# A change to a kernel

A Trainium2 kernel in Tile. Each change is traced through the code before it is run; then its result is given, and at the end why.

## The inputs

From the reference program:

~~~python
kernel_name = 'mk_prb_d1_jaxref_r4_9d34b8'
_drawn_inputs = setup_inputs
def setup_inputs(seed: int=0):
    np.random.seed(seed)
    _w = jnp.asarray
    def _L0_attn_setup():
        import jax, jax.numpy as jnp
        import numpy as np
        B, L, C, H, W = (4, 1024, 256, 16, 128)
        D = C // H
        STRIDE = W // 2
        def _local_attention(x, w_qkv, b_qkv, w_out, b_out):
            b, l, c = x.shape
            pad = -l % W
            x = jnp.pad(x, ((0, 0), (0, pad), (0, 0)))
            lp = l + pad
            qkv = (x @ w_qkv + b_qkv).reshape(b, lp, 3, H, D).transpose(2, 0, 3, 1, 4)
            q, k, v = (qkv[0], qkv[1], qkv[2])
            nw = (lp - W) // STRIDE + 1
            idx = jnp.arange(nw)[:, None] * STRIDE + jnp.arange(W)[None, :]
            qw = q[:, :, idx, :]
            kw = k[:, :, idx, :]
            vw = v[:, :, idx, :]
            scores = jnp.einsum('bhnqd,bhnkd->bhnqk', qw, kw) / jnp.sqrt(jnp.float32(D))
            probs = jax.nn.softmax(scores, axis=-1)
            ow = jnp.einsum('bhnqk,bhnkd->bhnqd', probs, vw)
            o = ow.transpose(0, 2, 3, 1, 4).reshape(b, nw * W, c)
            o = o @ w_out + b_out
            return o[:, :l, :]
        key = jax.random.key(seed)
        k0, k1, k2 = jax.random.split(key, 3)
        s = 0.02
        return {'x': jax.random.normal(k0, (B, L, C), jnp.float32), 'w_qkv': jax.random.normal(k1, (C, 3 * C), jnp.float32) * s, 'b_qkv': jnp.zeros((3 * C,), jnp.float32), 'w_out': jax.random.normal(k2, (C, C), jnp.float32) * s, 'b_out': jnp.zeros((C,), jnp.float32)}
    _L0_attn_in = _L0_attn_setup()
    def _L0_ffn_setup():
        import jax, jax.numpy as jnp
        import numpy as np
        TOP_K = 2
        key = jax.random.key(seed)
        k1, k2, k3, k4 = jax.random.split(key, 4)
        B, T, D, H, E = (2, 512, 256, 512, 8)
        x = jax.random.normal(k1, (B, T, D), dtype=jnp.float32)
        w12 = jax.random.normal(k2, (E, 2 * H, D), dtype=jnp.float32) * D ** (-0.5)
        w3 = jax.random.normal(k3, (E, D, H), dtype=jnp.float32) * H ** (-0.5)
        gate_w = jax.random.normal(k4, (E, D), dtype=jnp.float32) * D ** (-0.5)
        return {'x': x, 'w12': w12, 'w3': w3, 'gate_w': gate_w}
    _L0_ffn_in = _L0_ffn_setup()
    _d = {'L0_attn_x': _L0_attn_in['x'], 'L0_attn_w_qkv': _L0_attn_in['w_qkv'], 'L0_attn_b_qkv': _L0_attn_in['b_qkv'], 'L0_attn_w_out': _L0_attn_in['w_out'], 'L0_attn_b_out': _L0_attn_in['b_out'], 'L0_ffn_w12': _L0_ffn_in['w12'], 'L0_ffn_w3': _L0_ffn_in['w3'], 'L0_ffn_gate_w': _L0_ffn_in['gate_w']}
    _x0 = _d['L0_attn_x']
    _d['L0_attn_x'] = jax.random.normal(jax.random.fold_in(jax.random.key(seed), 1), (8, 512, 256), dtype=_x0.dtype)
    del _x0
    return _d
def setup_inputs(seed=0):
    import zlib
    import numpy as np
    out = dict(_drawn_inputs(seed))
    spreads = {'L0_attn_b_qkv': (0.0, 0.285), 'L0_attn_b_out': (0.0, 0.1)}
    factors = {'L0_attn_w_qkv': 7.014}
    for name, (base, spread) in spreads.items():
        noise = np.random.default_rng([zlib.crc32(name.encode()), seed]).standard_normal(out[name].shape)
        drawn = base * np.exp(spread * noise) if base else spread * noise
        out[name] = jnp.asarray(drawn.astype(out[name].dtype))
    for name, factor in factors.items():
        out[name] = (out[name] * factor).astype(out[name].dtype)
    return out
~~~

## The kernel

This version passes the check below.

~~~python
from contextlib import ExitStack
import concourse.bass as bass
import concourse.tile as tile
from concourse import mybir
from concourse.masks import make_identity
from concourse._compat import with_exitstack
F32 = mybir.dt.float32
I32 = mybir.dt.int32
AF = mybir.ActivationFunctionType
ALU = mybir.AluOpType
AX = mybir.AxisListType
PSUM = bass.MemoryType.PSUM
DRAM = bass.MemoryType.DRAM
PE = mybir.EngineType.PE
SP = mybir.EngineType.SP
P = 128
B, L, C = 8, 512, 256
HEADS, D = 16, 16
W, STRIDE = 128, 64
NWIN = L // W
LQ = (NWIN - 1) * STRIDE + W
E, FF = 8, 512
KC = C // P
FC = FF // P
NT = L // P
HP = 32
NJ = P // HP
NG = HEADS // NJ
ND = NG // 2
VW = 18
NPAIR = HEADS // 2
VBUFS = 2
EPS = 1e-5
MASKED = -1e38
TT = B * NT
SLOTS = 2 * TT + E - 1
W3AT = KC * 2 * FF
EW = W3AT + FC * C
ROW = C + 4
GROUPS = ((0, 2), (2, 5), (5, 8))
TG = 3 * NT
SCAN = 8
REGION = B * L + P
SPARE = E * REGION
BEYOND = 1e6
FIRST, SECOND = (-(-(2 * b * L - E * (P - 1)) // P) for _, b in GROUPS[:2])
EARLY = 8
TILE_US = 5.5
REST = 1
@with_exitstack
def tile_attn_moe_block(
    ctx: ExitStack,
    tc: tile.TileContext,
    x: bass.AP,
    w_qk: bass.AP,
    b_qk: bass.AP,
    w_v: bass.AP,
    b_v: bass.AP,
    w_out: bass.AP,
    b_out: bass.AP,
    w12t: bass.AP,
    w3t: bass.AP,
    gate_wt: bass.AP,
    out: bass.AP,
):
    nc = tc.nc
    const = ctx.enter_context(tc.tile_pool(name="const", bufs=1))
    res = ctx.enter_context(tc.tile_pool(name="res", bufs=1))
    small = ctx.enter_context(tc.tile_pool(name="small", bufs=2))
    k5 = ctx.enter_context(tc.tile_pool(name="k5", bufs=4))
    we = ctx.enter_context(tc.tile_pool(name="we", bufs=3))
    k2 = ctx.enter_context(tc.tile_pool(name="k2", bufs=12))
    k1 = ctx.enter_context(tc.tile_pool(name="k1", bufs=12))
    ps_s = ctx.enter_context(tc.tile_pool(name="ps_s", bufs=4, space=PSUM))
    ps_h = ctx.enter_context(tc.tile_pool(name="ps_h", bufs=2, space=PSUM))
    ps_m = ctx.enter_context(tc.tile_pool(name="ps_m", bufs=1, space=PSUM))
    ps_t = ctx.enter_context(tc.tile_pool(name="ps_t", bufs=1, space=PSUM))
    dram = ctx.enter_context(tc.tile_pool(name="dram", bufs=1, space=DRAM))
    xg = dram.tile([SPARE + P, ROW], F32, name="xg")
    sums = out.rearrange("b l c -> (b l) c")
    row_all = res.tile([P, TT, ROW], F32, name="row_all")
    xnT = [res.tile([P, KC, L], F32, tag=f"xnT{b}", name=f"xnT{b}") for b in range(B)]
    def load(b, t0, t1):
        nc.sync.dma_start(
            out=row_all[:, b * NT + t0 : b * NT + t1, :C],
            in_=x[b, t0 * P : t1 * P].rearrange("(t p) c -> p t c", p=P),
        )
    for b in range(2):
        for t in range(0, NT, 2):
            load(b, t, t + 2)
    wqk_in = we.tile([P, EW], F32, tag="we", name="wqk_in")[:, : KC * 2 * NG * P]
    nc.sync.dma_start(
        out=wqk_in.rearrange("p (k m) -> p k m", k=KC),
        in_=w_qk.rearrange("(k p) s g m -> p k (s g m)", p=P),
    )
    for b in range(2, B):
        load(b, 0, NT)
    wv_in = k5.tile([P, KC, HEADS, VW], F32, tag="k5", name="wv_in")
    nc.sync.dma_start(
        out=wv_in.rearrange("p k h d -> p k (h d)"),
        in_=w_v.rearrange("(k p) m -> p k m", p=P),
    )
    eps = const.tile([P, 1], F32, name="eps")
    nc.gpsimd.memset(eps, EPS)
    gw = const.tile([P, KC, P], F32, name="gw")
    nc.gpsimd.memset(gw, 0.0)
    nc.scalar.dma_start(
        out=gw[:, :, :E], in_=gate_wt.rearrange("(k p) e -> p k e", p=P)
    )
    bqk = const.tile([P, 2 * NG], F32, name="bqk")
    nc.scalar.dma_start(out=bqk, in_=b_qk)
    bv_in = k5.tile([P, HEADS * VW], F32, tag="k5", name="bv_in")
    nc.sync.dma_start(out=bv_in, in_=b_v.partition_broadcast(P))
    wo = const.tile([P, KC, C], F32, name="wo")
    for c in range(NG):
        nc.sync.dma_start(
            out=wo[c * HP : (c + 1) * HP],
            in_=w_out.rearrange("(c k r) m -> c r k m", c=NG, k=KC)[c],
        )
    bo = const.tile([P, C], F32, name="bo")
    nc.sync.dma_start(out=bo, in_=b_out.partition_broadcast(P))
    added = [
        nc.sync.dma_start(
            out=sums.rearrange("(p r) c -> p (r c)", p=P),
            in_=x.rearrange("b (q r) c -> (b q) (r c)", q=P // B),
        )
    ]
    ident = const.tile([P, P], F32, name="ident")
    make_identity(nc, ident)
    nc.gpsimd.iota(
        row_all[:, :, C : C + 1].bitcast(I32),
        pattern=[[P, TT], [0, 1]],
        base=0,
        channel_multiplier=1,
    )
    order = const.tile([P, E], F32, name="order")
    for e in range(E):
        nc.gpsimd.memset(order[:, e : e + 1], float(e - E))
    region = const.tile([P, E], F32, name="region")
    for e in range(E):
        nc.gpsimd.memset(region[:, e : e + 1], float(e * REGION))
    afteri = const.tile([P, E], I32, name="afteri")
    nc.gpsimd.iota(afteri, pattern=[[REGION, E]], base=0, channel_multiplier=1)
    after = const.tile([P, E], F32, name="after")
    nc.gpsimd.tensor_copy(after, afteri)
    ones = const.tile([P, P], F32, name="ones")
    nc.gpsimd.memset(ones, 1.0)
    earlier = const.tile([P, P], F32, name="earlier")
    nc.gpsimd.affine_select(
        out=earlier,
        in_=ones,
        compare_op=ALU.is_gt,
        fill=0.0,
        base=0,
        pattern=[[1, P]],
        channel_multiplier=-1,
    )
    none = const.tile([P, E, ROW], F32, name="none")
    nc.vector.memset(none, 0.0)
    nc.gpsimd.iota(
        none[:, 0, C : C + 1].bitcast(I32), pattern=[[0, 1]], base=0, channel_multiplier=1
    )
    nc.scalar.dma_start(out=xg[SPARE:], in_=none[:, 0, :])
    pairi = const.tile([P, 2], I32, name="pairi")
    nc.gpsimd.iota(pairi, pattern=[[P, 2]], base=0, channel_multiplier=1)
    pair = const.tile([P, 2], F32, name="pair")
    nc.gpsimd.tensor_copy(pair, pairi)
    placei = k2.tile([P, P], I32, tag="k2", name="placei")
    nc.gpsimd.iota(placei, pattern=[[1, P]], base=1, channel_multiplier=0)
    places = const.tile([P, P], F32, name="places")
    nc.gpsimd.tensor_copy(places, placei)
    counti = const.tile([P, SLOTS], I32, name="counti")
    nc.gpsimd.iota(counti, pattern=[[1, SLOTS]], base=0, channel_multiplier=0)
    count = const.tile([P, SLOTS], F32, name="count")
    nc.gpsimd.tensor_copy(count, counti)
    scan = []
    for i in range(2):
        t = const.tile([P, SCAN + 1 + TG, E], F32, tag=f"scan{i}", name=f"scan{i}")
        nc.gpsimd.memset(t[:, : SCAN + 1, :], 0.0)
        scan.append(t)
    tiles = []
    shift = const.tile([P, E], F32, name="shift")
    nc.gpsimd.memset(shift, BEYOND)
    for i in range(2):
        t = const.tile([P, E + E], F32, tag=f"tiles{i}", name=f"tiles{i}")
        nc.gpsimd.memset(t[:, :E], 0.0)
        tiles.append(t)
    mpads = []
    for i in range(2):
        mpad = const.tile([P, NG, P], F32, tag=f"mpad{i}", name=f"mpad{i}")
        nc.gpsimd.memset(mpad, 0.0)
        mpads.append(mpad)
    vs = []
    for i in range(VBUFS):
        v = const.tile([P, NPAIR, 2 * HP], F32, tag=f"v{i}", name=f"v{i}")
        nc.gpsimd.memset(v, 0.0)
        vs.append(v)
    half = const.tile([P, 2 * HP], F32, name="half")
    nc.gpsimd.memset(half, 0.0)
    nc.gpsimd.memset(half[:, :D], 1.0)
    nc.gpsimd.memset(half[:, HP + D :], 1.0)
    wqk = const.tile([P, KC, 2, ND, P], F32, name="wqk")
    wide = wqk_in.rearrange("p (k a g j r) -> p k a g j r", k=KC, a=2, g=NG, j=NJ)
    for k in range(KC):
        for a in range(2):
            for d in range(ND):
                nc.gpsimd.tensor_copy(
                    wqk[:, k, a, d, :].rearrange("p (j s r) -> p s j r", j=NJ, s=2),
                    wide[:, k, a, 2 * d : 2 * d + 2, :, :D],
                )
    own = const.tile([P, 2], F32, name="own")
    halves = ident.rearrange("p (j s r) -> p j s r", j=NJ, s=2)
    swap = k2.tile([P, NJ, 2, D], F32, tag="k2", name="swap")
    for i in range(2):
        nc.vector.tensor_reduce(own[:, i : i + 1], halves[:, :, i, :], AX.XY, ALU.add)
        nc.vector.tensor_copy(swap[:, :, i, :], halves[:, :, 1 - i, :])
    own_q = const.tile([P, 2], F32, name="own_q")
    nc.vector.tensor_scalar(own_q, own, D**-0.5, None, ALU.mult)
    bqk_s = const.tile([P, 2 * NG], F32, name="bqk_s")
    swapped = ps_m.tile([P, 512], F32, tag="m", name="swapped")
    nc.tensor.matmul(
        swapped[:, : 2 * NG],
        swap.rearrange("p j s r -> p (j s r)"),
        bqk,
        start=True,
        stop=True,
    )
    nc.vector.tensor_copy(bqk_s, swapped[:, : 2 * NG])
    bq = const.tile([P, 2, NG], F32, name="bq")
    for i, b_ in enumerate((bqk, bqk_s)):
        nc.vector.tensor_scalar(bq[:, i, :], b_[:, :NG], D**-0.5, None, ALU.mult)
    wv = const.tile([P, KC, HEADS, D], F32, name="wv")
    nc.gpsimd.tensor_copy(wv, wv_in[:, :, :, :D])
    bv = small.tile([P, KC, NG, 2 * D], F32, tag="bv", name="bv", bufs=1)
    bv_heads = bv_in.rearrange("p (c k s d) -> p k c s d", c=NG, k=KC, s=2)
    for k in range(KC):
        nc.gpsimd.tensor_copy(
            bv[:, k].rearrange("p c (s d) -> p c s d", s=2), bv_heads[:, k, :, :, :D]
        )
    sides = ps_t.tile([P, 2, C], F32, tag="t", name="sides")
    def pass_bias():
        pb = ps_h.tile([P, 512], F32, tag="h", name="pb")
        for k in range(KC):
            nc.tensor.transpose(
                pb[:, k * P : (k + 1) * P], bv[:, k].rearrange("p c d -> p (c d)"), ident
            )
        bvs = small.tile([P, KC * P], F32, tag="bvs", name="bvs", bufs=1)
        nc.scalar.copy(bvs, pb[:, : KC * P])
        pb = ps_h.tile([P, 512], F32, tag="h", name="pb")
        for k in range(KC):
            nc.tensor.matmul(
                pb[:, :C],
                bvs[:, k * P : (k + 1) * P],
                wo[:, k, :],
                start=(k == 0),
                stop=(k == KC - 1),
            )
        nc.vector.tensor_tensor(bo, pb[:, :C], bo, ALU.add)
    norms = []
    def measure(b, behind=None):
        xn = row_all[:, b * NT : (b + 1) * NT, :C]
        mv = small.tile([P, NT, 2], F32, tag="mv", name="mv")
        for t in range(NT):
            st = small.tile([P, 6], F32, tag="st", name="st")
            stats = nc.vector.bn_stats(st, xn[:, t, :])
            if behind is not None:
                in_order(stats, behind)
            nc.vector.bn_aggr(mv[:, t, :], st)
        rstd = const.tile([P, NT], F32, tag=f"rstd{b}", name=f"rstd{b}")
        nc.scalar.activation(rstd, mv[:, :, 1], AF.Sqrt, bias=eps)
        nc.vector.reciprocal(rstd, rstd)
        off = const.tile([P, NT], F32, tag=f"off{b}", name=f"off{b}")
        nc.vector.scalar_tensor_tensor(
            off, mv[:, :, 0], -1.0, rstd, ALU.mult, ALU.mult
        )
        norms.append((rstd, off))
    def turn_tokens(b):
        xn = row_all[:, b * NT : (b + 1) * NT, :C]
        rstd, off = norms[b]
        for t in range(NT):
            if t % 2:
                nc.scalar.activation(
                    xn[:, t, :],
                    xn[:, t, :],
                    AF.Identity,
                    bias=off[:, t : t + 1],
                    scale=rstd[:, t : t + 1],
                )
            else:
                nc.vector.tensor_scalar(
                    xn[:, t, :],
                    xn[:, t, :],
                    rstd[:, t : t + 1],
                    off[:, t : t + 1],
                    ALU.mult,
                    ALU.add,
                )
        for k in range(KC):
            pt = ps_s.tile([P, L], F32, tag="s", name="pt")
            for t in range(NT):
                nc.tensor.transpose(
                    pt[:, t * P : (t + 1) * P], xn[:, t, k * P : (k + 1) * P], ident
                )
            if k % 2:
                nc.vector.tensor_copy(xnT[b][:, k, :], pt)
            else:
                nc.scalar.copy(xnT[b][:, k, :], pt)
    def gate(b):
        scores = ps_s.tile([P, NT, P], F32, tag="s", name="scores")
        for t in range(NT):
            for k in range(KC):
                nc.tensor.matmul(
                    scores[:, t, :],
                    xnT[b][:, k, t * P : (t + 1) * P],
                    gw[:, k, :],
                    start=(k == 0),
                    stop=(k == KC - 1),
                )
        return scores[:, :, :E]
    def desk(t, name):
        return small.tile([P, TG + 1, E], F32, tag=name, name=name)[:, :t, :]
    def row(t, name, dtype=F32):
        return small.tile([P, TG], dtype, tag=name, name=name)[:, :t]
    def over_e(t):
        return t.unsqueeze(2).to_broadcast([P, t.shape[-1], E])
    def part(n, name):
        return (
            const.tile([P, n], I32, name=f"expert_{name}"),
            const.tile([P, n], I32, name=f"begin_{name}"),
            const.tile([P, n], F32, name=f"less_{name}"),
        )
    ends = (FIRST, SECOND, SLOTS)
    parts = [
        part(n - m, f"part{j}") for j, (m, n) in enumerate(zip((0,) + ends[:-1], ends))
    ]
    def group_of(i):
        return sum(i >= end for end in ends[:-1])
    def entry(i):
        j = group_of(i)
        return parts[j], i - (0, FIRST, SECOND)[j]
    def choose(group, scores):
        t0, t = group[0] * NT, (group[1] - group[0]) * NT
        order_b = order.unsqueeze(1).to_broadcast([P, t, E])
        s, hit, one1, rest, one2, both = (
            desk(t, n) for n in ("s", "hit", "one1", "rest", "one2", "both")
        )
        m1, m2, first = row(t, "m1"), row(t, "m2"), row(t, "first")
        rows = row_all[:, t0 : t0 + t, :]
        def first_best(sc, m, one, first):
            nc.vector.tensor_tensor(hit, sc, over_e(m), ALU.is_ge)
            nc.vector.tensor_tensor(hit, hit, order_b, ALU.mult)
            nc.vector.tensor_reduce(first, hit, AX.X, ALU.min)
            nc.vector.tensor_tensor(one, order_b, over_e(first), ALU.is_equal)
        for i, part in enumerate(scores):
            nc.vector.tensor_copy(s[:, i * NT : (i + 1) * NT, :], part)
        nc.vector.tensor_reduce(m1, s, AX.X, ALU.max)
        first_best(s, m1, one1, rows[:, :, C + 1])
        nc.vector.scalar_tensor_tensor(rest, one1, MASKED, s, ALU.mult, ALU.add)
        nc.vector.tensor_reduce(m2, rest, AX.X, ALU.max)
        nc.vector.tensor_tensor(m1, m1, m2, ALU.subtract)
        nc.scalar.activation(rows[:, :, C + 2], m1, AF.Tanh, scale=0.5)
        nc.vector.tensor_scalar(
            rows[:, :, C + 3], rows[:, :, C + 2], -0.5, 0.5, ALU.mult, ALU.add
        )
        first_best(rest, m2, one2, first)
        nc.vector.tensor_tensor(both, one1, one2, ALU.add)
        nc.vector.tensor_copy(scan[0][:, SCAN + 1 : SCAN + 1 + t, :], both)
        step, a = 1, 0
        while step <= t:
            nc.vector.tensor_tensor(
                scan[1 - a][:, SCAN : SCAN + 1 + t, :],
                scan[a][:, SCAN : SCAN + 1 + t, :],
                scan[a][:, SCAN - step : SCAN + 1 + t - step, :],
                ALU.add,
            )
            step, a = 2 * step, 1 - a
        before = desk(t + 1, "before")
        nc.vector.tensor_copy(before, scan[a][:, SCAN : SCAN + 1 + t, :])
        ranked = nc.vector.tensor_copy(scan[0][:, SCAN, :], before[:, t, :])
        return ranked, t0, t, one1, one2, both, before
    idle = const.tile([P, 2, E], F32, name="idle")
    def note_idle(both, rank):
        others = small.tile([P, 2, E], F32, tag="others", name="others", bufs=1)
        nc.vector.tensor_scalar(others, both[:, :2, :], -1.0, 1.0, ALU.mult, ALU.add)
        nc.vector.scalar_tensor_tensor(
            idle,
            rank[:, : 2 * E].rearrange("p (t e) -> p t e", e=E),
            -1.0,
            pair.unsqueeze(2).to_broadcast([P, 2, E]),
            ALU.mult,
            ALU.add,
        )
        nc.vector.scalar_tensor_tensor(idle, idle, 1.0, others, ALU.add, ALU.mult)
    def idle_tokens(total):
        inverse = small.tile([P, E], F32, tag="inverse", name="inverse", bufs=1)
        for e0 in range(0, E, NG):
            token = bank("token").rearrange("p (e q) -> p e q", q=P)
            for e in range(e0, e0 + NG):
                if e % 2 == 0:
                    at = k2.tile([P, 2, 2, P], F32, tag="k2", name="at")
                    nc.vector.tensor_tensor(
                        at,
                        places.unsqueeze(1).unsqueeze(1).to_broadcast([P, 2, 2, P]),
                        idle[:, :, e : e + 2]
                        .rearrange("p t e -> p e t")
                        .unsqueeze(3)
                        .to_broadcast([P, 2, 2, P]),
                        ALU.is_equal,
                    )
                for t in range(2):
                    nc.tensor.matmul(
                        token[:, e - e0, :],
                        at[:, e % 2, t, :],
                        pair[:, t : t + 1].to_broadcast([P, P]),
                        start=(t == 0),
                        stop=(t == 1),
                    )
            nc.vector.tensor_copy(inverse[:, e0 : e0 + NG], token[:, :, 0])
        some, few = (
            small.tile([P, E], F32, tag=n, name=n, bufs=1) for n in ("some", "few")
        )
        nc.vector.tensor_scalar(some, inverse, pair[:, :1], None, ALU.subtract)
        nc.vector.tensor_scalar(few, total, float(P), None, ALU.is_lt)
        nc.vector.tensor_tensor(some, some, few, ALU.mult)
        nc.vector.tensor_scalar(
            none[:, :, C].bitcast(I32), some, pair[:, :1], None, ALU.add
        )
    def place(t0, t, one1, one2, both, before):
        pr = bank("rank")[:, : t * E]
        nc.tensor.matmul(
            pr,
            ones,
            before[:, :t, :].rearrange("p t e -> p (t e)"),
            start=True,
            stop=False,
        )
        nc.tensor.matmul(
            pr, earlier, both.rearrange("p t e -> p (t e)"), start=False, stop=True
        )
        slot = desk(t, "slot")
        nc.vector.tensor_tensor(
            slot,
            pr.rearrange("p (t e) -> p t e", e=E),
            region.unsqueeze(1).to_broadcast([P, t, E]),
            ALU.add,
        )
        found = []
        for i, one in enumerate((one1, one2)):
            at, ix = row(t, "at"), row(t, f"ix{i}", I32)
            nc.vector.tensor_tensor(one, one, slot, ALU.mult)
            nc.vector.tensor_reduce(at, one, AX.X, ALU.add)
            nc.vector.tensor_copy(ix, at)
            found.append(ix)
        if t0 == 0:
            note_idle(both, pr)
        return t0, t, found
    def running(held):
        nc.vector.tensor_copy(tiles[0][:, E:], held)
        step, i = 1, 0
        while step < E:
            nc.vector.tensor_tensor(
                tiles[1 - i][:, E:],
                tiles[i][:, E:],
                tiles[i][:, E - step : 2 * E - step],
                ALU.add,
            )
            step, i = 2 * step, 1 - i
        return tiles[i][:, E:]
    def table(n, part, held, taken):
        expert, begin, less = part
        nc.vector.tensor_scalar(
            shift[:, : E - 1], held[:, : E - 1], float(-P), float(REGION), ALU.mult, ALU.add
        )
        if taken is not None:
            skip = small.tile([P, E], F32, tag="skip", name="skip", bufs=1)
            nc.vector.tensor_tensor(
                skip[:, : E - 1], taken[:, 1:], taken[:, : E - 1], ALU.subtract
            )
            nc.vector.scalar_tensor_tensor(
                shift[:, : E - 1],
                skip[:, : E - 1],
                float(P),
                shift[:, : E - 1],
                ALU.mult,
                ALU.add,
            )
        upto = running(held)
        past = small.tile([P, SLOTS, E], F32, tag="past", name="past", bufs=1)[:, :n, :]
        nc.vector.tensor_tensor(
            past,
            count[:, :n].unsqueeze(2).to_broadcast([P, n, E]),
            upto.unsqueeze(1).to_broadcast([P, n, E]),
            ALU.is_ge,
        )
        nc.vector.tensor_reduce(less, past[:, :, : E - 1], AX.X, ALU.add)
        nc.vector.tensor_copy(expert, less)
        nc.vector.tensor_scalar(less, less, float(-E), None, ALU.add)
        nc.vector.tensor_tensor(
            past, past, shift.unsqueeze(1).to_broadcast([P, n, E]), ALU.mult
        )
        to = small.tile([P, SLOTS], F32, tag="to", name="to", bufs=1)[:, :n]
        nc.vector.tensor_reduce(to, past, AX.X, ALU.add)
        nc.vector.scalar_tensor_tensor(to, count[:, :n], float(P), to, ALU.mult, ALU.add)
        if taken is not None:
            begun = small.tile([P, 1], F32, tag="begun", name="begun", bufs=1)
            nc.vector.tensor_scalar(begun, taken[:, :1], float(P), None, ALU.mult)
            nc.vector.tensor_scalar(to, to, begun, None, ALU.add)
        nc.vector.tensor_scalar(begin, to, float(SPARE), None, ALU.min)
    used = const.tile([P, 1 + E], F32, name="used")
    nc.gpsimd.memset(used, 0.0)
    wholes = [const.tile([P, E], F32, tag=f"whole{j}", name=f"whole{j}") for j in range(2)]
    def totals(before, t):
        total = bank("total")[:, :E]
        nc.tensor.matmul(total, ones, before[:, t, :], start=True, stop=True)
        return total
    def fill(total, most, off):
        full = small.tile([P, E, TT], F32, tag="full", name="full", bufs=1)[:, :, :most]
        rows = small.tile([P, E], F32, tag="rows", name="rows", bufs=1)
        nc.vector.tensor_scalar(rows, total, off, None, ALU.add)
        nc.vector.scalar_tensor_tensor(
            full,
            count[:, :most].unsqueeze(1).to_broadcast([P, E, most]),
            float(P),
            rows.unsqueeze(2).to_broadcast([P, E, most]),
            ALU.mult,
            ALU.is_lt,
        )
        held = small.tile([P, E], F32, tag="held", name="held", bufs=1)
        nc.vector.tensor_reduce(held, full, AX.X, ALU.add)
        return held
    def full_tiles(j, before, t):
        taken = wholes[j - 1] if j else None
        held = fill(totals(before, t), GROUPS[j][1] * NT, float(1 - P))
        if j:
            nc.vector.tensor_tensor(held, held, taken, ALU.subtract)
        n = ends[j] - (ends[j - 1] if j else 0)
        table(n, parts[j], held, taken)
        nc.vector.tensor_scalar(used[:, 1:], running(held), float(n), None, ALU.min)
        nc.vector.tensor_tensor(wholes[j], used[:, 1:], used[:, :E], ALU.subtract)
        if j:
            nc.vector.tensor_tensor(wholes[j], wholes[j], taken, ALU.add)
    def other_tiles(before, t):
        total = totals(before, t)
        beyond = small.tile([P, E], F32, tag="beyond", name="beyond", bufs=1)
        beyond_i = small.tile([P, E], I32, tag="beyond_i", name="beyond_i", bufs=1)
        nc.vector.tensor_tensor(beyond, total, after, ALU.add)
        nc.vector.tensor_copy(beyond_i, beyond)
        rows = small.tile([P, E], F32, tag="all_rows", name="all_rows", bufs=1)
        nc.vector.tensor_copy(rows, total)
        idle_tokens(rows)
        total = rows
        held = fill(total, TT, 0.0)
        nc.vector.tensor_tensor(held, held, wholes[1], ALU.subtract)
        table(SLOTS - SECOND, parts[2], held, wholes[1])
        return beyond_i
    def in_order(ins, other):
        tc.add_manual_dep(
            ins.ins,
            other.ins.name,
            mybir.DependencyInfo(
                mybir.DependencyClass.NoSync, mybir.DependencyReason.SCHED_ONLY
            ),
            reason="order of issue",
        )
    def add(dma):
        tc.add_manual_dep(
            dma.ins,
            added[-1].ins.name,
            mybir.DependencyInfo(
                mybir.DependencyClass.Sync, mybir.DependencyReason.DATA
            ),
            reason="sums in the same rows",
        )
        if last is not None and sent:
            in_order(dma, sent[-1])
        added.append(dma)
    sent, counts, last = [], [], None
    def send(rows, ix):
        i = nc.gpsimd.indirect_dma_start(
            out=xg,
            out_offset=bass.IndirectOffsetOnAxis(ap=ix, axis=0),
            in_=rows,
            in_offset=None,
        )
        if sent:
            tc.declare_no_dep(i.ins, group="sent", reason="no two rows go to one place")
        tc.add_to_no_dep_group("sent", i.ins)
        for j in range(len(counts)):
            tc.declare_no_dep(i.ins, group=f"full{j}", reason="no row of these tiles")
            tc.add_to_no_dep_group(f"full{j}", i.ins)
        if last is not None:
            in_order(i, added[-1])
            tc.add_manual_dep(
                i.ins,
                last.ins.name,
                mybir.DependencyInfo(
                    mybir.DependencyClass.Sync, mybir.DependencyReason.DATA
                ),
                reason="few at a time",
            )
        sent.append(i)
    def rows_of(t0, t, found):
        return [
            (row_all[:, t0 + i, :], ix[:, i : i + 1]) for i in range(t) for ix in found
        ]
    banks = [(ps_m, "m"), (ps_h, "h"), (ps_h, "h")]
    def bank(name):
        banks.append(banks.pop(0))
        pool, tag = banks[-1]
        return pool.tile([P, 512], F32, tag=tag, name=name)
    def attention(b):
        qT = k5.tile([P, NG, LQ], F32, tag="k5", name=f"qT{b}")
        kT = k5.tile([P, NG, LQ], F32, tag="k5", name=f"kT{b}")
        for d in range(ND):
            for side, dst in ((0, qT), (1, kT)):
                pq = bank("pq")
                for k in range(KC):
                    nc.tensor.matmul(
                        pq[:, :LQ],
                        wqk[:, k, side, d, :],
                        xnT[b][:, k, :LQ],
                        start=(k == 0),
                        stop=(k == KC - 1),
                    )
                for i, b_ in enumerate((bqk, bqk_s)):
                    g = 2 * d + i
                    bias = b_[:, side * NG + g : side * NG + g + 1]
                    if side == 0 and len(banks) > 1:
                        nc.scalar.activation(
                            dst[:, g, :],
                            pq[:, :LQ],
                            AF.Identity,
                            bias=bq[:, i, g : g + 1],
                            scale=own_q[:, i : i + 1],
                        )
                    elif side == 0:
                        nc.vector.tensor_scalar(
                            dst[:, g, :],
                            pq[:, :LQ],
                            bias,
                            own_q[:, i : i + 1],
                            ALU.add,
                            ALU.mult,
                        )
                    else:
                        nc.scalar.activation(
                            dst[:, g, :],
                            pq[:, :LQ],
                            AF.Identity,
                            bias=bias,
                            scale=own[:, i : i + 1],
                        )
                yield
        for n in range(NWIN):
            yield from window(b, n, qT, kT)
        add(
            nc.gpsimd.dma_start(
                out=out[b].rearrange("(t p) c -> p t c", p=P),
                in_=row_all[:, b * NT : (b + 1) * NT, :C],
                accum_op=ALU.add,
            )
        )
    def window(b, n, qT, kT):
        w0 = n * STRIDE
        pv = bank("pval")
        for k in range(KC):
            nc.tensor.matmul(
                pv[:, :C],
                xnT[b][:, k, w0 : w0 + W],
                wv[:, k].rearrange("p h d -> p (h d)"),
                start=(k == 0),
                stop=(k == KC - 1),
            )
        v = vs[b % VBUFS]
        nc.scalar.copy(
            v.rearrange("p a (u d) -> p a u d", d=D)[:, :, ::3, :],
            pv[:, :C].rearrange("p (a u d) -> p a u d", a=NPAIR, d=D),
        )
        mpad = mpads[b % 2]
        scs = [ps_s.tile([P, NG, W], F32, tag="s", name=f"sc{j}") for j in range(NJ)]
        for g in range(NG):
            for j in range(NJ):
                rows = slice(j * HP, (j + 1) * HP)
                nc.tensor.matmul(
                    scs[j][:, g, :],
                    qT[rows, g, w0 : w0 + W],
                    kT[rows, g, w0 : w0 + W],
                    start=True,
                    stop=True,
                )
        for j in range(NJ):
            at = j * HP + D
            nc.vector.tensor_reduce(
                mpad.rearrange("p (d s) c -> p d (s c)", s=2)[:, :, at : at + P - D + 1 : P - D],
                scs[j].rearrange("p (d s) k -> p d s k", s=2),
                AX.X,
                ALU.max,
                negate=True,
            )
        yield
        pm = bank("pm")
        for g in range(NG):
            nc.tensor.transpose(pm[:, g * P : (g + 1) * P], mpad[:, g, :], ident)
        qa = k2.tile([P, NG, W], F32, tag="k2", name="qa")
        nc.vector.tensor_tensor(
            qa, pm.rearrange("p (g q) -> p g q", g=NG), qT[:, :, w0 : w0 + W], ALU.add
        )
        yield
        sts = [ps_s.tile([P, NG, W], F32, tag="s", name=f"scT{j}") for j in range(NJ)]
        for g in range(NG):
            for j in range(NJ):
                rows = slice(j * HP, (j + 1) * HP)
                nc.tensor.matmul(
                    sts[j][:, g, :],
                    kT[rows, g, w0 : w0 + W],
                    qa[rows, g, :],
                    start=True,
                    stop=True,
                )
        prs = []
        for j in range(NJ):
            pr = k2.tile([P, NG, W], F32, tag="k2", name="pr")
            nc.scalar.activation(pr, sts[j], AF.Exp)
            prs.append(pr)
        yield
        po = ps_s.tile([P, 2, KC, W], F32, tag="s", name="po")
        for j in range(NJ):
            k, side = divmod(j, 2)
            half_ = slice(side * HP, (side + 1) * HP)
            for i, of in enumerate((lambda g: v[:, g * KC + k, half_], lambda g: half[:, half_])):
                for g in range(NG):
                    nc.tensor.matmul(
                        po[g * HP : (g + 1) * HP, i, k, :],
                        of(g),
                        prs[j][:, g, :],
                        start=(j == 0 and i == 0),
                        stop=(j == NJ - 1 and i == 1),
                        skip_group_check=True,
                    )
        oT = k1.tile([P, KC, W], F32, tag="k1", name="oT")
        nc.vector.reciprocal(oT, po[:, 1])
        nc.vector.tensor_tensor(oT, po[:, 0], oT, ALU.mult)
        yield
        pp = bank("pp")
        for k in range(KC):
            nc.tensor.matmul(
                pp[:, :C], oT[:, k, :], wo[:, k, :], start=(k == 0), stop=(k == KC - 1)
            )
        nc.vector.tensor_tensor(row_all[:, b * NT + n, :C], pp[:, :C], bo, ALU.add)
        yield
    def in_turn(gens):
        live, gens = [], list(gens)
        while gens or live:
            while gens and len(live) < 2:
                live.append(gens.pop(0))
            for g in list(live):
                if next(g, live) is live:
                    live.remove(g)
                else:
                    yield
    def fetch(i):
        g = k1.tile([P, ROW], F32, tag="k1", name="xgt")
        (_, begin, _), k = entry(i)
        at = nc.values_load(
            begin[0:1, k : k + 1],
            engines=(SP,),
            min_val=0,
            max_val=SPARE,
            skip_runtime_bounds_check_because="SPARE at most",
        )
        dma = nc.sync.dma_start(out=g, in_=xg[bass.ds(at, P), :])
        j = group_of(i)
        if j < len(ends) - 1:
            tc.declare_no_dep(
                dma.ins, group=f"full{j}", reason="no row of these tiles is among those sent later"
            )
            tc.add_to_no_dep_group(f"full{j}", dma.ins)
        assert len(counts) > j
        for s in sent[: counts[j]]:
            tc.add_manual_dep(
                dma.ins,
                s.ins.name,
                mybir.DependencyInfo(
                    mybir.DependencyClass.Sync, mybir.DependencyReason.DATA
                ),
                reason="rows of any tile may come with any of these",
            )
        return g
    def turn(g):
        for k in range(KC):
            nc.tensor.transpose(
                sides[:, 0, k * P : (k + 1) * P], g[:, k * P : (k + 1) * P], ident
            )
        gT = k1.tile([P, KC, P], F32, tag="k1", name="xgT")
        nc.scalar.copy(gT.rearrange("p k t -> p (k t)"), sides[:, 0])
        return gT
    def weights(i):
        (expert, _, _), k = entry(i)
        e = nc.values_load(
            expert[0:1, k : k + 1],
            engines=(SP,),
            min_val=0,
            max_val=E - 1,
            skip_runtime_bounds_check_because="a count of at most E - 1",
        )
        w = we.tile([P, EW], F32, tag="we", name="we")
        nc.sync.dma_start(
            out=w[:, :W3AT].rearrange("p (k h) -> p k h", k=KC),
            in_=w12t[bass.ds(e, 1)].rearrange("o (k p) h -> p (o k) h", p=P),
        )
        nc.sync.dma_start(
            out=w[:, W3AT:].rearrange("p (k c) -> p k c", k=FC),
            in_=w3t[bass.ds(e, 1)].rearrange("o (k p) c -> p (o k) c", p=P),
        )
        return w
    def hidden(gT, w, half):
        nonlocal last
        p = ps_h.tile([P, FC, P], F32, tag="h", name=f"h{half + 1}")
        for f in range(FC):
            for k in range(KC):
                at = k * 2 * FF + half * FF + f * P
                product = nc.tensor.matmul(
                    p[:, f, :],
                    w[:, at : at + P],
                    gT[:, k, :],
                    start=(k == 0),
                    stop=(k == KC - 1),
                )
        last = product
        return p.rearrange("p f t -> p (f t)")
    def gated(ph):
        s = k2.tile([P, FF], F32, tag="k2", name="tanh")
        nc.scalar.activation(s, ph[0], AF.Tanh, scale=0.5)
        nc.vector.scalar_tensor_tensor(s, s, 1.0, ph[0], ALU.add, ALU.mult)
        hid = k2.tile([P, FF], F32, tag="k2", name="hid")
        nc.vector.tensor_tensor(hid, ph[1], s, ALU.mult)
        return hid
    def project(i, g, hid, w):
        py = sides[:, 1]
        for f in range(FC):
            nc.tensor.matmul(
                py,
                hid[:, f * P : (f + 1) * P],
                w[:, W3AT + f * C : W3AT + (f + 1) * C],
                start=(f == 0),
                stop=(f == FC - 1),
            )
        (_, _, less), k = entry(i)
        wt = small.tile([P, 2], F32, tag="wt", name="wt")
        nc.vector.scalar_tensor_tensor(
            wt[:, 0:1],
            g[:, C + 1 : C + 2],
            less[:, k : k + 1],
            g[:, C + 2 : C + 3],
            ALU.is_equal,
            ALU.mult,
        )
        nc.vector.tensor_scalar(
            wt[:, 1:2], wt[:, 0:1], g[:, C + 3 : C + 4], 0.5, ALU.add, ALU.mult
        )
        y = k1.tile([P, C], F32, tag="k1", name="y")
        nc.vector.tensor_scalar(y, py, wt[:, 1:2], None, ALU.mult)
        add(
            nc.gpsimd.indirect_dma_start(
                out=sums,
                out_offset=bass.IndirectOffsetOnAxis(
                    ap=g[:, C : C + 1].bitcast(I32), axis=0
                ),
                in_=y,
                in_offset=None,
                compute_op=ALU.add,
            )
        )
    def experts():
        ws = [weights(0), weights(1)]
        got = [fetch(0), fetch(1)]
        turned = turn(got[0])
        before = None
        for i in range(SLOTS):
            if i + 2 in ends[:-1]:
                send_all(1 + ends.index(i + 2))
            if i + 2 < SLOTS:
                got.append(fetch(i + 2))
            ph = [hidden(turned, ws[i], 0)]
            yield 1.8
            if i + 1 < SLOTS:
                following = turn(got[i + 1])
            if i + 1 == SLOTS:
                project(*before)
            ph.append(hidden(turned, ws[i], 1))
            hid = gated(ph)
            yield 2.0
            if before is not None and i + 1 < SLOTS:
                project(*before)
            if i + 2 < SLOTS:
                ws.append(weights(i + 2))
            yield 1.7
            before = (i, got[i], hid, ws[i])
            turned = following
        project(*before)
    with tc.manual_schedule(engines={PE}):
        stages = in_turn(attention(b) for b in range(B))
        n_stages = B * (2 * ND + 5 * NWIN)
        done = 0
        def stage(n):
            nonlocal done
            for _ in range(n):
                next(stages)
                done += 1
        (b0, b1), (b2, b3), (b4, b5) = GROUPS
        for b in range(b1):
            measure(b)
        for b in range(b1):
            turn_tokens(b)
        ranked, *chosen = choose(GROUPS[0], [gate(b) for b in range(b1)])
        stage(EARLY)
        for r in rows_of(*place(*chosen)):
            send(*r)
        counts.append(len(sent))
        for b in range(b2, b3):
            measure(b, ranked if b > b2 else None)
            if b == b2:
                full_tiles(0, chosen[-1], chosen[1])
        scores = []
        for b in range(b2, b3):
            turn_tokens(b)
            scores.append(gate(b))
        pass_bias()
        _, *chosen = choose(GROUPS[1], scores)
        waiting = rows_of(*place(*chosen))
        del banks[1:]
        def others():
            nonlocal chosen
            measure(b4)
            yield
            full_tiles(1, chosen[-1], chosen[1])
            yield
            scores = []
            for b in range(b4, b5):
                turn_tokens(b)
                if b + 1 < b5:
                    measure(b + 1)
                yield
                scores.append(gate(b))
                yield
            _, *chosen = choose(GROUPS[2], scores)
            for _ in range(5):
                yield
            later = rows_of(*place(*chosen))
            yield
            yield
            beyond = other_tiles(chosen[-1], chosen[1])
            later.extend((none[:, e, :], beyond[:, e : e + 1]) for e in range(E))
            send_all(1)
            waiting.extend(later)
            yield
        steps = others()
        def send_all(j):
            if j == 2:
                for _ in steps:
                    pass
            while waiting and len(counts) <= j:
                send(*waiting.pop(0))
            if len(counts) <= j:
                counts.append(len(sent))
        due, at, sends = 0.0, 0.0, 0.0
        for us in experts():
            at += us
            due += us * (n_stages - EARLY) / ((SLOTS - REST) * TILE_US)
            while due >= 1.0 and done < n_stages:
                stage(1)
                due -= 1.0
            next(steps, None)
            if len(counts) == 1:
                sends += us * (counts[0] * 3 / 2) / ((FIRST - 2) * TILE_US)
            else:
                sends += us * (counts[0] * 2) / ((SECOND - FIRST - 2) * TILE_US)
            while sends >= 1.0 and waiting:
                send(*waiting.pop(0))
                sends -= 1.0
            sends = min(sends, 1.0)
            if done == n_stages:
                next(stages, None)
def kernel(
    L0_attn_x,
    L0_attn_w_qkv,
    L0_attn_b_qkv,
    L0_attn_w_out,
    L0_attn_b_out,
    L0_ffn_w12,
    L0_ffn_w3,
    L0_ffn_gate_w,
):
    import numpy as np
    import concourse.bacc as bacc
    from concourse.bass_utils import run_bass_kernel_spmd
    w_qkv = np.asarray(L0_attn_w_qkv).reshape(C, 3, HEADS, D)
    b_qkv = np.asarray(L0_attn_b_qkv).reshape(3, HEADS, D)
    f32 = np.float32
    w_qk = np.zeros((C, 2, HEADS, HP), f32)
    w_qk[..., :D] = w_qkv[:, :2]
    b_qk = np.zeros((2, HEADS, HP), f32)
    b_qk[..., :D] = b_qkv[:2]
    b_qk[1, :, D] = 1.0
    w_v = np.zeros((C, HEADS, VW), f32)
    w_v[..., :D] = w_qkv[:, 2]
    b_v = np.zeros((HEADS, VW), f32)
    b_v[..., :D] = b_qkv[2]
    b_v[:, D] = 1.0
    ins = {
        "x": np.asarray(L0_attn_x),
        "w_qk": w_qk.reshape(C, 2, NG, P),
        "b_qk": b_qk.reshape(2 * NG, P).T,
        "w_v": w_v.reshape(C, HEADS * VW),
        "b_v": b_v.reshape(HEADS * VW),
        "w_out": np.asarray(L0_attn_w_out),
        "b_out": np.asarray(L0_attn_b_out),
        "w12t": np.asarray(L0_ffn_w12).transpose(0, 2, 1),
        "w3t": np.asarray(L0_ffn_w3).transpose(0, 2, 1),
        "gate_wt": np.asarray(L0_ffn_gate_w).T,
    }
    nc = bacc.Bacc("TRN2", target_bir_lowering=False, num_devices=1)
    arrays, args = {}, []
    for name, a in ins.items():
        a = np.ascontiguousarray(a)
        arrays[f"in_{name}"] = a
        args.append(
            nc.dram_tensor(
                f"in_{name}", a.shape, mybir.dt.from_np(a.dtype), kind="ExternalInput"
            ).ap()
        )
    args.append(nc.dram_tensor("out_0", (B, L, C), F32, kind="ExternalOutput").ap())
    with tile.TileContext(nc) as tc:
        tile_attn_moe_block(tc, *args)
    r = run_bass_kernel_spmd(nc, [arrays], core_ids=[0])
    return r.results[0]["out_0"]
~~~

## The check

Each version is built for the chip and then run in the instruction-level simulator with its race detector on. The run must end, and the outputs must be finite and agree with the reference within bounds. A version can fail by a data race, a semaphore race, a deadlock, NaN or inf, wrong values, a read of memory that it has not written, or a refusal by the build. The simulator fills memory that was never written with NaN and refuses most reads of bytes that still belong to an earlier tile. Tile gives a tile its slot at its first write; tiles of one tag take their slots in the order in which the code first writes them, while other ready work may be reordered; a deadlock over slots is found when the kernel is built.

## Change 1, to the kernel above

~~~diff
--- before.py
+++ after.py
@@ -195,10 +195,6 @@
         v = const.tile([P, NPAIR, 2 * HP], F32, tag=f"v{i}", name=f"v{i}")
         nc.gpsimd.memset(v, 0.0)
         vs.append(v)
-    half = const.tile([P, 2 * HP], F32, name="half")
-    nc.gpsimd.memset(half, 0.0)
-    nc.gpsimd.memset(half[:, :D], 1.0)
-    nc.gpsimd.memset(half[:, HP + D :], 1.0)
     wqk = const.tile([P, KC, 2, ND, P], F32, name="wqk")
     wide = wqk_in.rearrange("p (k a g j r) -> p k a g j r", k=KC, a=2, g=NG, j=NJ)
     for k in range(KC):
@@ -603,6 +599,7 @@
         return [
             (row_all[:, t0 + i, :], ix[:, i : i + 1]) for i in range(t) for ix in found
         ]
+    unused = const.tile([P, W], F32, name="unused")
     banks = [(ps_m, "m"), (ps_h, "h"), (ps_h, "h")]
     def bank(name):
         banks.append(banks.pop(0))
@@ -697,6 +694,20 @@
                 ALU.max,
                 negate=True,
             )
+        total = small.tile([P, KC, NG, 2], F32, tag="total", name="total")
+        def sums_of(j):
+            k, side = divmod(j, 2)
+            for g in range(NG):
+                at = j * HP + (1 - g % 2) * D
+                nc.scalar.activation(
+                    unused,
+                    scs[j][:, g, :],
+                    AF.Exp,
+                    bias=mpad[:, g, at : at + 1],
+                    accum_out=total[:, k, g, side : side + 1],
+                )
+        for j in range(NJ // 2):
+            sums_of(j)
         yield
         pm = bank("pm")
         for g in range(NG):
@@ -704,6 +715,14 @@
         qa = k2.tile([P, NG, W], F32, tag="k2", name="qa")
         nc.vector.tensor_tensor(
             qa, pm.rearrange("p (g q) -> p g q", g=NG), qT[:, :, w0 : w0 + W], ALU.add
+        )
+        for j in range(NJ // 2, NJ):
+            sums_of(j)
+        nc.vector.reciprocal(total, total)
+        share = k1.tile([P, KC, NG * 2, D], F32, tag="k1", name="share")
+        nc.vector.tensor_copy(
+            share.rearrange("p k a d -> p (k a) d"),
+            total.rearrange("p k g s -> p (k g s)").unsqueeze(2).to_broadcast([P, HEADS, D]),
         )
         yield
         sts = [ps_s.tile([P, NG, W], F32, tag="s", name=f"scT{j}") for j in range(NJ)]
@@ -722,24 +741,30 @@
             pr = k2.tile([P, NG, W], F32, tag="k2", name="pr")
             nc.scalar.activation(pr, sts[j], AF.Exp)
             prs.append(pr)
+        turned = bank("shares")[:, :C]
+        for k in range(KC):
+            nc.tensor.transpose(
+                turned[:, k * P : (k + 1) * P],
+                share[:, k].rearrange("p a d -> p (a d)"),
+                ident,
+            )
+        shares = k1.tile([P, KC, W], F32, tag="k1", name="shares")
+        nc.scalar.copy(shares.rearrange("p k q -> p (k q)"), turned)
         yield
-        po = ps_s.tile([P, 2, KC, W], F32, tag="s", name="po")
+        po = ps_s.tile([P, NG, W], F32, tag="s", name="po")[:, :KC, :]
         for j in range(NJ):
             k, side = divmod(j, 2)
-            half_ = slice(side * HP, (side + 1) * HP)
-            for i, of in enumerate((lambda g: v[:, g * KC + k, half_], lambda g: half[:, half_])):
-                for g in range(NG):
-                    nc.tensor.matmul(
-                        po[g * HP : (g + 1) * HP, i, k, :],
-                        of(g),
-                        prs[j][:, g, :],
-                        start=(j == 0 and i == 0),
-                        stop=(j == NJ - 1 and i == 1),
-                        skip_group_check=True,
-                    )
+            for g in range(NG):
+                nc.tensor.matmul(
+                    po[g * HP : (g + 1) * HP, k, :],
+                    v[:, g * KC + k, side * HP : (side + 1) * HP],
+                    prs[j][:, g, :],
+                    start=(j == 0),
+                    stop=(j == NJ - 1),
+                    skip_group_check=True,
+                )
         oT = k1.tile([P, KC, W], F32, tag="k1", name="oT")
-        nc.vector.reciprocal(oT, po[:, 1])
-        nc.vector.tensor_tensor(oT, po[:, 0], oT, ALU.mult)
+        nc.vector.tensor_tensor(oT, po, shares, ALU.mult)
         yield
         pp = bank("pp")
         for k in range(KC):
~~~

### Trace

1. The hunks, in order.
 - `half` (const, 256 B) and its three memsets go.
 - `unused`, const `[P, W]`, 512 B, one buffer, is added.
 - Window stage 1 adds `total` (small, 2 slots, 64 B) and `sums_of(0)`, `sums_of(1)`: ScalarE Exp reads of `scs[j]` with a bias from `mpad`, main output `unused`, accumulator output in `total`.
 - Stage 2 adds `sums_of(2)`, `sums_of(3)`, a reciprocal, and `share` (k1).
 - Stage 3 adds two transposes into `bank("shares")` and a copy to `shares` (k1).
 - Stage 4: `po` uses two of its four `[P, W]` blocks, the `half` matmuls go, and `oT` is `po` times `shares`.

2. Does the bias find the right maximum? The reduce writes flat columns `at = j*HP + D` and `at + P - D` of a `(s c)` pair of groups. For j=1 these are 48 and 160: group even, column 48; group odd, column 32. `at = j * HP + (1 - g % 2) * D` gives 48 for even g and 32 for odd g. They are the same bytes, written in the same stage, holding the negated maximum. Each exponent is then at most about 0 and each sum at least about 1, so the reciprocal is finite.

3. Do the shares line up with `po`? Head j of group g lands in rows `g*32 + side*16 + d`, block k, since `v` has data in u=0 and u=3 of four 16-wide pieces and zeros in the others. `share[:, k]` has column `(g*2+s)*16 + d`, which the transpose turns into that same row. j=3, g=2 gives k=1, side=1, row 80 + d on both sides. The values agree.

4. Do the `po` flags survive? At j=0, each g starts its own quadrant, and the Trainium skill's PSUM page gives a zero region of one bank by the written quadrants. j=1 adds in block 0. j=2 finds clear bits in block 1 and overwrites, and j=3 adds. Only blocks 0 and 1 are read, and both are written.

5. Operand rules and space. ScalarE may read PSUM and write SBUF, VectorE reads one PSUM tensor in the `oT` multiply, and the transpose is fp32 128x128 in and out. Growth is 512 - 256 + 128 = 384 B, and `share` and `shares` (1024 B) fit the 1040 B k1 slot. An approximate SBUF sum is 206.5 KB before 32 B padding, against about 212,800 B. About 6 KB is left, so space does not refuse the build.

6. Does another `bank` call change which entry survives `del banks[1:]`? Before that line come eight `pq` calls from `stage(EARLY)`, two `rank` and one `total`: 11, with no window among them. The front is the same `(ps_h, "h")` as before. The later `shares` tile is copied out inside its own stage, so one h slot beside a live `h1` is enough.

7. k1 liveness in code order: four fetched `xgt`, two `xgT`, one `y`, and two windows with at most two tiles each. That is 11 of 12 slots, so no cycle arises there.

8. ps_s has `bufs=4`, and one window's `scs` takes all four. Formerly the four reduces in stage 1 were their last readers. Now `for j in range(NJ // 2, NJ): sums_of(j)` stands after the `yield`, so `scs[2]` and `scs[3]` stay held across it. What runs in between? `in_turn` steps both live generators: `for g in list(live)`. The eight EARLY stages give attention 0 (A) and attention 1 (B) four projections each. The next steps are A window 0 stage 1, B window 0 stage 1, A stage 2.

9. B stage 1 on TensorE, in code order under `manual_schedule(engines={PE})`: for g=0, j=0,1,2,3, then g=1. B's `sc0` and `sc1` can take the two slots that A's `sc0` and `sc1` release after their reduces and sums. B's `sc2`, first written at g=0, j=2, needs a third slot, held by A's `sc2` or `sc3`. TensorE stands there, with B's `sc0` holding only its g=0 block.

10. Can A's `sums_of(2)` run early and release that slot? Its inputs are ready: A's `sc2` is complete and A's `mpad` is reduced, and B uses the other `mpads` entry. `total` has two slots, one each for A and B. By those operands alone ScalarE could take it ahead of B, so held slots do not by themselves prove a deadlock.

11. Its main output is the remaining operand. `unused` is one const tile, written whole by every activation. Tile orders overlapping writes as written: A sums 0, A sums 1, B sums 0, B sums 1, then A sums 2. A's `sums_of(2)` must therefore follow B's `sums_of(0)` and `sums_of(1)`, although no one reads `unused`.

12. B's `sums_of(0)` needs its bias from `mpad`, written by a reduce over the whole of B's `sc0`, g=0..3. Matmuls g=1..3 of `sc0` stand behind g=0, j=2 on TensorE. The ring closes: B `sc2` first write, slot of A `sc2`, A `sums_of(2)`, write order on `unused`, B `sums_of(0)`, B reduce 0, B matmul g=1 j=0, B `sc2` first write. A's `sc3` gives the same ring through `sums_of(3)`.

13. Could anything break it? Later pairs keep stepping in turn, but the first pair already meets the ring. The `turn_tokens` and `gate` tiles that share ps_s only add demand. No other pool supplies tag `s`: 4+2+1+1 banks are all eight.

14. Values, flags, space and operand legality close. The deciding fault is that two ps_s banks are held across a yield, with their release tied behind the other window by the single `unused` tile. It does not depend on timing, so the forecast is a deadlock found when the kernel is built. The remaining doubt is whether the builder keeps the write-after-write edge between two ScalarE writes.

Verdict before the run: it deadlocks (chance of passing: 14 in 100).

### Result

The version deadlocked.

~~~text
DeadlockException: Deadlock detected!
Tile wt_1347 (needed by I-1348, InstTensorScalarPtr from kernel.py::875) is waiting for a slot of tag 'wt' (without tag= or offset=, a tile's tag is its name) of pool 'small' (bufs=2); all of that tag's slots are held by wt_1049, wt_1230.
Tile we_1060 (needed by I-1061, InstDMACopy from kernel.py::832) is waiting for a slot of tag 'we' (without tag= or offset=, a tile's tag is its name) of pool 'we' (bufs=3); all of that tag's slots are held by we_695, we_701, we_851.
Tile sc2_860 (needed by I-864, InstMatmult from kernel.py::681) is waiting for a slot of tag 's' of pool 'ps_s' (bufs=4); all of that tag's slots are held by sc0_858, sc1_859, sc2_777, sc3_778.
If the tiles on a line above must be live at the same time, raise bufs= for their tag or give some of them another tag.
  line 1058, in kernel: with tile.TileContext(nc) as tc:
~~~

## Trying a fix

Step 12's ring: `sc2_860` is B's first write, waiting while `sc2_777` and `sc3_778` are A's held tiles; `sc0_858` and `sc1_859` are B's own. The `wt` and `we` lines likely follow. All four sums belong before the yield, so `unused` order never points backwards.

~~~diff
--- before.py
+++ after.py
@@ -707,5 +707,5 @@
                     accum_out=total[:, k, g, side : side + 1],
                 )
-        for j in range(NJ // 2):
+        for j in range(NJ):
             sums_of(j)
         yield
@@ -717,6 +717,4 @@
             qa, pm.rearrange("p (g q) -> p g q", g=NG), qT[:, :, w0 : w0 + W], ALU.add
         )
-        for j in range(NJ // 2, NJ):
-            sums_of(j)
         nc.vector.reciprocal(total, total)
         share = k1.tile([P, KC, NG * 2, D], F32, tag="k1", name="share")
~~~

With all four `sums_of` calls in stage 1, every reader of A's `scs` precedes B's first score matmul in the code, and the writes of `unused` follow the same order, so the ring cannot form. No tile or byte is added. `total` still needs one slot per live window, and tag `k1` stays at 11 of 12. The remaining risk is a second fault hidden by the deadlock, such as a wrong value in the shares or another slot wait. Chance of passing: 85 in 100.

The patched version passed the check.

The run confirms that the patched version builds and agrees with the reference; it was not run on a chip. The patch cures the fault for the check: score slots are released by reads that stand before the next window's writes. It gives up keeping the last two sums in stage 2, after the yield. Giving each live window its own `unused` is another place, untested and dependent on reordering.

## Why change 1 failed

The rule: when all of a tag's slots are held, the release of at least one of them must not depend on the tile that waits for a slot. It comes from the code and from the build's refusal; the edge through `unused` is read from the code, since the message does not name it. Before the change the four reduces in stage 1 were the last readers of `scs`, so no score tile was held across the `yield`.

On a chip. The build stops while the instructions are being ordered, so no program exists and nothing reaches a chip.

The trace in hindsight. Steps 8 to 12 decided it, and the first message shows the picture they predicted. Recounted and holding: 11 `bank` calls before `del banks[1:]`, at most 11 of 12 k1 slots, 384 B of growth, columns 48 and 32 for j=1, and row 80 + d for j=3, g=2.

Step 11 rested on the builder keeping the order of writes to `unused`. The message does not name that edge, but step 10 finds A's sums otherwise ready, so the deadlock supports it. The pass of the patched version does not test the edge alone, since its patch ends both the hold across the `yield` and the backward order. That pass does bear out the values and flags of steps 2 to 4, which the deadlock had left unrun.

To carry over. When a change moves the last read of a tile past a `yield` between interleaved generators, list what the other generator first writes to the same slots in that gap, and check whether any dependence, here the order of writes to a shared throwaway output, puts the releasing read behind a write that waits for the slot.
